# A change to a kernel

A Trainium2 kernel in raw Bass. Each change is traced through the code before it is run; then its result is given, and at the end why.

## The inputs

The reference program's inputs, by name, type and shape:

~~~text
L0_attn_x: float32 [1, 4096, 256]
L0_attn_in_ln_w: float32 [256]
L0_attn_in_ln_b: float32 [256]
L0_attn_q_ln_w: float32 [256]
L0_attn_q_ln_b: float32 [256]
L0_attn_k_ln_w: float32 [256]
L0_attn_k_ln_b: float32 [256]
L0_attn_out_ln_w: float32 [256]
L0_attn_out_ln_b: float32 [256]
L0_attn_W_in: float32 [256, 1024]
L0_attn_W_out: float32 [512, 256]
L0_attn_Wq: float32 [256, 512]
L0_attn_bq: float32 [512]
L0_attn_Wk: float32 [256, 512]
L0_attn_bk: float32 [512]
L0_attn_smear_factor: float32 [16]
L0_attn_log_scale: float32 [16]
L0_ffn_wqkv: float32 [2, 256, 1536]
L0_ffn_q_scale: float32 [2, 64]
L0_ffn_k_scale: float32 [2, 64]
L0_ffn_wo: float32 [2, 512, 256]
L0_ffn_ln_g: float32 [2, 256]
L0_ffn_ln_b: float32 [2, 256]
L0_ffn_w1: float32 [2, 256, 1364]
L0_ffn_b1: float32 [2, 1364]
L0_ffn_w2: float32 [2, 682, 256]
L0_ffn_b2: float32 [2, 256]
~~~

## The kernel

This version passes the check below. Parts that the changes do not touch are left out, as marked.

~~~python
from contextlib import ExitStack
import numpy as np
import concourse.bass as bass
from concourse import mybir
F32 = mybir.dt.float32
F32R = mybir.dt.float32r
ALU = mybir.AluOpType
ACT = mybir.ActivationFunctionType
AX_X = mybir.AxisListType.X
P = 128
D = 256
DC = D // P
TOKENS = 4096
NW = TOKENS // P
# ... lines 15 to 18 left out
MH, MD = 16, 32
ME = MH * MD
MG = ME // P
MR = P // MD
MV = MD + 1
# ... lines 24 to 54 left out
    before = np.where(i >= j, f(0), f(MASKED)).astype(f)
# ... lines 56 to 62 left out
    at, n = {}, 0
    for name, a in parts.items():
        at[name] = (n, n + a.shape[1])
# ... lines 66 to 79 left out
        self.k, self.c, self.low = k, c, low
# ... lines 81 to 83 left out
    def back(self, d):
        return Unit(self.k, self.c - d, self.low - d)
# ... lines 86 to 89 left out
class Steps:
    def __init__(self, sem, names):
        self.sem, self.names, self.next = sem, names.split(), 0
    def done(self, name):
        assert self.names[self.next] == name, (self.names[self.next], name)
        self.next = (self.next + 1) % len(self.names)
        return self.sem
    def at(self, name, unit):
        return len(self.names) * unit.number() + self.names.index(name) + 1
def build(nc, x_d, in_w, in_b, q_w, q_b, k_w, k_b, out_w, out_b, W_in, W_out, Wq, bq, Wk, bk,
# ... lines 100 to 106 left out
    with ExitStack() as ctx:
# ... lines 108 to 113 left out
        def sem(name):
            return ctx.enter_context(nc.semaphore(name))
# ... lines 116 to 130 left out
        wout_s = sb("wout_s", [P, ME // P, D])
        wqkv_s, wqkv_in = sb_halves("wqkv_s", [P, 2, DC, 3 * E])
        wo_s, wo_in = sb_halves("wo_s", [P, 2, E // P, D])
        w1_s = sb("w1_s", [P, DC, 2 * HIDP])
        w2_s = sb("w2_s", [P, HC, D])
        b1_s = [sb(f"b1_s{l}", [P, 2 * HC]) for l in range(LAYERS)]
        b2_s = sb("b2_s", [P, D])
        rot_scale = [sb(f"rot_scale{l}", [P, 4, 2, HD // 2]) for l in range(LAYERS)]
        bias_mix = sb("bias_mix", [P, 4, ME])
        out_w_s = sb("out_w_s", [P, D])
        out_b_s = sb("out_b_s", [P, D])
# ... lines 142 to 149 left out
        x_s = sb("x_s", [P, 2, D])
        xn = sb("xn", [P, 2, D])
        xh = sb("xh", [P, D])
# ... lines 153 to 158 left out
        p_lin = mix_work[:, 2 * ME:3 * ME]
        p_tanh = mix_work[:, 3 * ME:4 * ME]
        att = mix_work[:, :].rearrange("p (r g i) -> p r g i", r=MR, g=MG)
        gate = sb("gate", [P, ME])
# ... lines 163 to 166 left out
        v_mix = sb("v_mix", [P, MH, MV])
# ... lines 168 to 174 left out
        state = sb("state", [P, MG, MR * MV])
        o_den = sb("o_den", [P, 2, 2 * MR])
        o_rec = sb("o_rec", [P, 2, 2 * MR])
        stats_y = sb("stats_y", [P, 6])
        mv_y = sb("mv_y", [P, 2])
        small_y = sb("small_y", [P, 2])
        y_n = sb("y_n", [P, D])
        s_out = sb("s_out", [P, D])
# ... lines 183 to 202 left out
        x1 = sb("x1", [P, 2, D])
        x1_shift = sb("x1_shift", [P, 2, P])
        x1b = sb("x1b", [P, 2, D])
# ... lines 206 to 208 left out
        h_n = sb("h_n", [P, D])
# ... lines 210 to 213 left out
        x2 = sb("x2", [P, D])
        s_in = s_out
        x_in = y_n
        y_tanh = gel[:, 0:2, :].rearrange("p a b -> p (a b)")
        y_out = gate[:, 0:D]
        bank = [ctx.enter_context(nc.psum_tensor(f"bank{i}", [P, 512], F32)) for i in range(8)]
        mix_bank = bank[0:2]
        proj_bank = bank[2]
        att_bank = bank[3:6]
# ... lines 223 to 232 stand in the diff
        proj_act = Steps(sem("proj_act"), "halo xt q k square v qt kt")
        proj_dve = Steps(sem("proj_dve"), "xl sqsum clip cos rot knorm ql kl")
        proj_pool = Steps(sem("proj_pool"), "table other inv")
        att_pe = Steps(sem("att_pe"), "sa0 sa1 sb0 sb1 ta0 ta1 pva tb0 tb1 pvb wo")
        att_act = Steps(sem("att_act"), "ea0 ea1 eb0 ta0 ta1 eb1 pva tb0 tb1 pvb")
        att_dve = Steps(sem("att_dve"), "sa0 ma0 sa1 ma1 sb0 mb0 ra0 na0 ra1 na1 rb0 nb0 sb1 mb1 "
                        "rb1 nb1 la lb x1")
        att_pool = Steps(sem("att_pool"), "x1b")
        mlp_pe = Steps(sem("mlp_pe"), "ht g0 a0 ga w2")
        mlp_act = Steps(sem("mlp_act"), "ht g0 ga")
        mlp_dve = Steps(sem("mlp_dve"), "stat aggr var hn a0 ga x2")
        mlp_pool = Steps(sem("mlp_pool"), "rstd")
        fin_act = Steps(sem("fin_act"), "tanh")
        fin_dve = Steps(sem("fin_dve"), "u us out")
# ... lines 247 to 264 left out
        setup_pe = Steps(sem("setup_pe"), "cols vp q k b1_0 b1_1")
        setup_act = Steps(sem("setup_act"), "scale smear mix_h qkv_0 wo_0 qkv_1 wo_1")
        setup_dve = Steps(sem("setup_dve"), "cols spread bias rneg rcopy smear1 smear2 keep eps half mix_l "
# ... lines 268 to 274 left out
        QKV_CUT = {0: 0, NW: 1}
        WO_CUT = {1: 0, NW + 1: 1}
        W1_FOLD = {1: 0, NW + 2: 1}
# ... lines 278 to 281 left out
        window = lambda u: u if u.low < NW else u.back(NW)
        layer = lambda u: 0 if u.low < NW else 1
        def halved(ap):
            return ap.bitcast(F32R)
        def iterations(eng, body):
            edge = 4
            for first, last in ((0, NW), (NW, UNITS)):
# ... lines 289 to 298 left out
        def turn_bank(u, a):
            return proj_bank if u.low < NW else mix_bank[a]
        def norm_cols(n):
            return cols[:, n * DC:(n + 1) * DC]
        def streams(i):
            return (i if i.low < NW else None,
# ... lines 305 to 307 left out
                    i.back(3) if i.low >= NW + 3 else None)
        @block.sync
        def _(sp):
# ... lines 311 to 330 left out
            sp.dma_start(bias_mix[:, 2, :], everywhere(bq)).then_inc(small_loaded, 16)
            sp.dma_start(bias_mix[:, 3, :], everywhere(bk)).then_inc(small_loaded, 16)
# ... lines 333 to 335 left out
            for r in range(MR):
                sp.dma_start(smear_s[r * MD:(r + 1) * MD, :],
                             smear.rearrange("(g r) -> r g", r=MR)[r:r + 1, :].to_broadcast([MD, MG]),
# ... lines 339 to 343 left out
            def load_wqkv(l):
                sp.dma_start(wqkv_in[:, 1, :, :], wqkv[l].rearrange("(c p) n -> p c n", p=P)).then_inc(wqkv_loaded, 16)
# ... lines 346 to 360 left out
            load_wqkv(0)
# ... lines 362 to 365 left out
            def body(i):
                mix, proj, att_u, mlp_u, fin = streams(i)
                if i.low + 1 < NW:
# ... lines 369 to 373 left out
                elif i.low + 1 < UNITS and i.low + 1 >= NW:
# ... lines 375 to 377 left out
                    if n.low >= NW + 2:
                        sp.wait_ge(proj_pe.sem, proj_pe.at("xt", n.back(2)))
# ... lines 380 to 389 left out
                if proj is not None and layer(proj) == 1:
                    rows = row(window(proj))
                    sp.wait_ge(att_dve.sem, att_dve.at("x1", proj.back(2)))
                    sp.dma_start(x_res[:, proj.parity, :], x2_d[rows, :]).then_inc(res_loaded[proj.parity], 16)
# ... lines 394 to 398 left out
                if mlp_u is not None and layer(mlp_u) == 1:
                    w = window(mlp_u)
                    rows = row(w)
                    if w.low == 0:
                        sp.wait_ge(s_stored, 16 * NW)
                    sp.dma_start(s_in[:, :], s_d[rows, :]).then_inc(s_loaded, 16)
                    sp.dma_start(x_in[:, :], x_f[rows, :]).then_inc(xin_loaded, 16)
                if att_u is not None:
                    a, p = att_u, att_u.parity
                    sp.wait_ge(att_dve.sem, att_dve.at("x1", a))
                    sp.dma_start(x1_shift[1:P, p, :], x1[0:P - 1, p, P:D]).then_inc(shifted[p], 16)
                    if a.back(1).exists():
                        sp.wait_ge(mlp_dve.sem, mlp_dve.at("hn", a.back(1)))
                    if a.low + 1 < UNITS:
                        last = zero_row if a.low == NW - 1 else x1[P - 1:P, p, P:D]
                        sp.dma_start(x1_shift[0:1, 1 - p, :], last).then_inc(shifted[1 - p], 16)
                if mlp_u is not None and mlp_u.low == NW - 1:
                    sp.wait_ge(mlp_pe.sem, mlp_pe.at("ga", mlp_u))
                    load_w1(1)
                if mlp_u is not None and layer(mlp_u) == 0:
# ... lines 419 to 431 stand in the diff
                    sp.wait_ge(att_pool.sem, att_pool.at("x1b", att_u))
                    load_b2(1)
                if mlp_u is not None and mlp_u.low == NW - 1:
                    sp.wait_ge(mlp_pe.sem, mlp_pe.at("w2", mlp_u))
                    load_w2(1)
            iterations(sp, body)
            sp.wait_ge(out_stored, 16 * NW)
            sp.wait_ge(s_stored, 16 * NW)
            sp.wait_ge(x2_stored, 16 * NW)
        @block.gpsimd
        def _(pool):
# ... lines 443 to 449 left out
            pool.memset(v_mix[:, :, MD:MV], 1.0).then_inc(setup_pool, 1)
# ... lines 451 to 454 left out
            def body(i):
                mix, proj, att_u, mlp_u, fin = streams(i)
# ... lines 457 to 462 left out
                if proj is not None:
                    u, p = proj, proj.parity
# ... lines 465 to 470 left out
                    pool.tensor_tensor(rot_t[:, :, :, :],
                                       rot_s[:, p, :, :].unsqueeze(2).to_broadcast([P, 4, 2, HD // 2]),
                                       rot_scale[layer(u)][:, :, :, :], ALU.mult).then_inc(proj_pool.done("table"), 1)
                if proj is not None:
                    u = proj
# ... lines 476 to 479 left out
                    for a in range(2):
                        for s in range(2):
                            ins = pool.tensor_tensor(o5[:, a, :, s, :], r5[:, a, :, 1 - s, :],
                                                     rot_t[:, 2 + a, s, :].unsqueeze(1).to_broadcast([P, H, HD // 2]),
                                                     ALU.mult)
                    ins.then_inc(proj_pool.done("other"), 1)
                if mix is not None:
                    n = mix
                    pool.wait_ge(mix_dve.sem, mix_dve.at("max", n))
                    qk_h = qk.rearrange("p (h d) -> p h d", d=MD)
                    pool.tensor_tensor(qk_h, qk_h, qk_max[:, :].unsqueeze(2).to_broadcast([P, 2 * MH, MD]),
                                       ALU.subtract).then_inc(mix_pool.done("sub"), 1)
                if proj is not None:
                    u, p = proj, proj.parity
                    pool.wait_ge(proj_dve.sem, proj_dve.at("clip", u))
                    root(inv_norm[:, p, :], sq_clip[:, :], 2 * H).then_inc(proj_pool.done("inv"), 1)
                if mix is not None:
                    n = mix
                    pool.wait_ge(mix_dve.sem, mix_dve.at("kinv", n))
                    k_h = qk[:, ME:2 * ME].rearrange("p (h d) -> p h d", d=MD)
                    pool.tensor_tensor(k_h, k_h, k_norm[:, :].unsqueeze(2).to_broadcast([P, MH, MD]),
                                       ALU.mult).then_inc(mix_pool.done("kn"), 1)
                    pool.wait_ge(mix_act.sem, mix_act.at("kt", n))
                    pool.tensor_tensor(kT_mix[:, :, :], kT_raw[:, :, 1:P + 1],
                                       keep_s[:, :].unsqueeze(2).to_broadcast([P, MG, P]),
                                       ALU.mult).then_inc(mix_pool.done("kkeep"), 1)
# ... lines 506 to 511 stand in the diff
                    if window(att_u).low == 0:
                        pool.wait_ge(b2_loaded, 16 * (layer(att_u) + 1))
                    pool.wait_ge(att_dve.sem, att_dve.at("x1", att_u))
                    pool.tensor_tensor(x1b[:, att_u.parity, :], x1[:, att_u.parity, :], b2_s[:, :],
                                       ALU.add).then_inc(att_pool.done("x1b"), 1)
                if i.low + 1 < NW:
                    norm2(i.back(-1))
                if mix is not None:
                    pool.wait_ge(mix_pe.sem, mix_pe.at("o1", mix))
                    pool.tensor_tensor(state[:, :, :], state[:, :, :],
                                       whole_decay.unsqueeze(2).to_broadcast([P, MG, MR * MV]),
                                       ALU.mult).then_inc(mix_pool.done("sdec"), 1)
                if mix is not None:
# ... lines 525 to 531 stand in the diff
                        pool.wait_ge(s_stored, 16 * n.number())
                    pool.wait_ge(mix_pool.sem, mix_pool.at("yw", n))
                    pool.tensor_tensor(s_out[:, :], y_n[:, :], out_b_s[:, :], ALU.add)\
                        .then_inc(mix_pool.done("s"), 1)
            def norm1(n):
# ... lines 537 to 543 left out
        def _(act):
# ... lines 545 to 575 left out
            def body(i):
                mix, proj, a, m, f = streams(i)
                if i.low in QKV_CUT:
                    cut_qkv(QKV_CUT[i.low])
                if proj is not None:
                    act.wait_ge(proj_pe.sem, proj_pe.at("xt", proj))
                    if proj.back(1).exists():
                        act.wait_ge(proj_dve.sem, proj_dve.at("xl", proj.back(1)))
                    if window(proj).low > 0:
# ... lines 585 to 588 left out
                    act.wait_ge(proj_act.sem, proj_act.at("halo", proj))
                    copy(halved(xT[:, 0, :, 1:P + 1]), proj_bank[:, 0:D].rearrange("p (c t) -> p c t", c=DC))\
                        .then_inc(proj_act.done("xt"), 1)
                if mix is not None:
                    act.wait_ge(mix_pe.sem, mix_pe.at("xt", mix))
                    copy(halved(xhT[:, 0, :, :]), mix_bank[0][:, 0:D].rearrange("p (c t) -> p c t", c=DC))\
                        .then_inc(mix_act.done("xt"), 1)
                if f is not None:
                    act.wait_ge(mlp_dve.sem, mlp_dve.at("x2", f))
                    act.activation(y_tanh, x2[:, :], ACT.Tanh, scale=0.5).then_inc(fin_act.done("tanh"), 1)
                if a is not None:
                    exps("a0", a)
                if proj is not None:
                    act.wait_ge(proj_pe.sem, proj_pe.at("q", proj))
# ... lines 603 to 606 left out
                if proj is not None:
                    act.wait_ge(proj_pe.sem, proj_pe.at("k", proj))
                    copy(raw[:, E:2 * E], proj_bank[:, :]).then_inc(proj_act.done("k"), 1)
                if m is not None:
                    act.wait_ge(mlp_pe.sem, mlp_pe.at("ht", m))
                    copy(hT_n[:, :, :], mlp_bank[1][:, 0:D].rearrange("p (c t) -> p c t", c=DC))\
                        .then_inc(mlp_act.done("ht"), 1)
                if proj is not None:
                    act.wait_ge(proj_act.sem, proj_act.at("k", proj))
# ... lines 616 to 619 left out
                if mix is not None:
                    act.wait_ge(mix_pool.sem, mix_pool.at("sub", mix))
                    act.activation(qk, qk, ACT.Exp).then_inc(mix_act.done("exp"), 1)
                if a is not None:
                    exps("b1", a)
                if mix is not None:
                    act.wait_ge(mix_dve.sem, mix_dve.at("p", mix))
                    act.activation(p_tanh, p_lin, ACT.Tanh, scale=0.5).then_inc(mix_act.done("tanh"), 1)
# ... lines 628 to 642 left out
                if mix is not None:
                    act.wait_ge(mix_pe.sem, mix_pe.at("kt", mix))
                    if mix.low > 0:
                        copy(kT_raw[:, :, 0:1], kT_raw[:, :, P:P + 1]).then_inc(mix_act.done("halo"), 1)
                    else:
                        copy(kT_raw[:, :, 0:1], zero_col[:, :].unsqueeze(1).to_broadcast([P, MG, 1]))\
                            .then_inc(mix_act.done("halo"), 1)
                    act.wait_ge(mix_act.sem, mix_act.at("halo", mix))
                    copy(kT_raw[:, :, 1:P + 1], mix_bank[0][:, :].rearrange("p (g i) -> p g i", g=MG))\
                        .then_inc(mix_act.done("kt"), 1)
                if mix is not None:
                    act.wait_ge(mix_pe.sem, mix_pe.at("qt", mix))
                    copy(qT_mix[:, :, :], mix_bank[1][:, :].rearrange("p (g i) -> p g i", g=MG))\
                        .then_inc(mix_act.done("qt"), 1)
# ... lines 657 to 666 left out
                if a is not None:
                    act.wait_ge(att_pe.sem, att_pe.at("pvb", a))
                    copy(halved(oT[:, 0, 2:4, :]), att_bank[0][:, 0:2 * P].rearrange("p (b i) -> p b i", b=2))\
                        .then_inc(att_act.done("pvb"), 1)
                if proj is not None:
                    act.wait_ge(proj_pe.sem, proj_pe.at("v", proj))
                    if a is not None:
                        act.wait_ge(att_pe.sem, att_pe.at("pvb", a))
                    copy(v_loc[:, proj.parity, :], proj_bank[:, :]).then_inc(proj_act.done("v"), 1)
                if proj is not None:
                    act.wait_ge(proj_pe.sem, proj_pe.at("qt", proj))
                    copy(halved(qT[:, 0, :, :]), turn_bank(proj, 0)[:, :].rearrange("p (g i) -> p g i", g=HP))\
                        .then_inc(proj_act.done("qt"), 1)
                if proj is not None:
                    act.wait_ge(proj_pe.sem, proj_pe.at("kt", proj))
# ... lines 682 to 686 left out
                if mix is not None:
                    act.wait_ge(mix_pe.sem, mix_pe.at("gt", mix))
                    copy(goT, mix_bank[0][:, :].rearrange("p (g i) -> p g i", g=MG))\
                        .then_inc(mix_act.done("gt"), 1)
            iterations(act, body)
        @block.vector
        def _(dve):
# ... lines 694 to 713 left out
            def norm2(n):
# ... lines 715 to 718 left out
                dve.tensor_scalar(xn[:, p, :], x_s[:, p, :], mv_x[:, 0:1], small_x[:, 1:2],
                                  ALU.subtract, ALU.mult).then_inc(norm_dve.done("xn"), 1)
                dve.tensor_scalar(small_x[:, 2:3], mv_x[:, 1:2], small_x[:, 1:2], small_x[:, 1:2],
                                  ALU.mult, ALU.mult).then_inc(norm_dve.done("sq"), 1)
# ... lines 723 to 725 left out
            def norm3(n):
                p = n.parity
                dve.wait_ge(norm_pool.sem, norm_pool.at("rstd2", n))
                if n.back(1).exists():
                    dve.wait_ge(mix_pe.sem, mix_pe.at("xt", n.back(1)))
                dve.tensor_scalar(xh[:, :], xn[:, p, :], small_x[:, 3:4], None, ALU.mult)\
                   .then_inc(norm_dve.done("xh"), 1)
            def scores(step, a, b):
# ... lines 734 to 745 left out
                dve.tensor_scalar(neg_max[:, 2 * s:2 * s + 2], row_max[:, 2 * s:2 * s + 2], -QK_SCALE, None,
                                  ALU.mult).then_inc(att_dve.done("m" + step), 1)
# ... lines 748 to 757 left out
            def heads(ap):
                return ap.rearrange("p (h d) -> p h d", d=MD)
            def mix_read(mix, g):
# ... lines 761 to 764 left out
                dve.wait_ge(mix_pe.sem, mix_pe.at("o" + k, mix))
                dve.scalar_tensor_tensor(den, b[:, :, MD], 2.0, q_eps[:, g * MR:(g + 2) * MR],
                                         ALU.mult, ALU.add).then_inc(mix_dve.done("den" + k), 1)
# ... lines 768 to 776 left out
            def state_add(mix, g):
                k = str(g // 2)
                b = mix_bank[g // 2][:, 0:2 * MR * MV].rearrange("p (g c) -> p g c", g=2)
                dve.wait_ge(mix_pe.sem, mix_pe.at("st" + k, mix))
                dve.wait_ge(mix_pool.sem, mix_pool.at("sdec", mix))
                for r in range(MR):
                    rows, cols = slice(r * MD, (r + 1) * MD), slice(r * MV, (r + 1) * MV)
                    ins = dve.tensor_tensor(state[rows, g:g + 2, cols], b[rows, :, cols],
                                            state[rows, g:g + 2, cols], ALU.add)
                ins.then_inc(mix_dve.done("st" + k), 1)
            def decay_scores(mix, r):
                b = mix_bank[r % 2][:, :].rearrange("p (g i) -> p g i", g=MG)
                dve.wait_ge(mix_pe.sem, mix_pe.at(f"s{r}", mix))
                dve.tensor_tensor(att[:, r, 0:MG // 2, :], b[:, 0:MG // 2, :], decay[:, r, :, :], ALU.mult)
                dve.tensor_tensor(att[:, r, MG // 2:MG, :], b[:, MG // 2:MG, :],
                                  causal.unsqueeze(1).to_broadcast([P, MG // 2, P]), ALU.mult)\
                   .then_inc(mix_dve.done(f"s{r}"), 1)
            def hidden_tail(m):
                bias = b1_s[layer(m)]
                dve.wait_ge(mlp_act.sem, mlp_act.at("ga", m))
                for j in range(4, HC):
                    ins = dve.scalar_tensor_tensor(hid[:, j, :], mlp_bank[0][:, (j - 2) * P:(j - 1) * P],
                                                   bias[:, j:j + 1], gel[:, j, :], ALU.add, ALU.mult)
# ... lines 800 to 806 left out
            dve.tensor_copy(bias_mix[:, 0, :], bank[0][:, :])
            dve.tensor_copy(bias_mix[:, 1, :], bank[1][:, :])
            dve.wait_ge(setup_pe.sem, setup_pe.at("k", ONCE))
            dve.tensor_tensor(bias_mix[:, 2, :], bank[2][:, :], bias_mix[:, 2, :], ALU.add)
            dve.tensor_tensor(bias_mix[:, 3, :], bank[3][:, :], bias_mix[:, 3, :], ALU.add)\
               .then_inc(setup_dve.done("bias"), 1)
            for l in range(LAYERS):
                ins = dve.tensor_scalar(rot_scale[l][:, 2:4, 0, :], rot_scale[l][:, 0:2, 1, :], -1.0, None, ALU.mult)
# ... lines 815 to 819 left out
            dve.tensor_scalar(smear_s[:, :], smear_s[:, :], 1.0, None, ALU.add).then_inc(setup_dve.done("smear1"), 1)
# ... lines 821 to 823 left out
            dve.tensor_scalar(keep_s[:, :], smear_s[:, :], -1.0, 1.0, ALU.mult, ALU.add)\
               .then_inc(setup_dve.done("keep"), 1)
            dve.tensor_scalar(head_eps[:, :], head_scale[:, :], 2 * EPS, None, ALU.mult)\
               .then_inc(setup_dve.done("eps"), 1)
            dve.tensor_scalar(out_w_s[:, :], out_w_s[:, :], 0.5, None, ALU.mult)
            dve.tensor_scalar(out_b_s[:, :], out_b_s[:, :], 0.5, None, ALU.mult)\
# ... lines 830 to 832 left out
            def low(w, w_in, c, scale):
                return dve.scalar_tensor_tensor(halved(w[:, 1, c, :]), w_in[:, 1, c, :], norm_cols(scale)[:, c:c + 1],
                                                w[:, 0, c, :], ALU.mult, ALU.subtract)
# ... lines 836 to 840 left out
            def cut_qkv(l):
                dve.wait_ge(setup_act.sem, setup_act.at(f"qkv_{l}", ONCE))
                dve.tensor_tensor(halved(wqkv_s[:, 1, :, :]), wqkv_in[:, 1, :, :], wqkv_s[:, 0, :, :], ALU.subtract)\
                   .then_inc(setup_dve.done(f"qkv_{l}"), 1)
            def cut_wo(l):
                dve.wait_ge(setup_act.sem, setup_act.at(f"wo_{l}", ONCE))
                dve.tensor_tensor(halved(wo_s[:, 1, :, :]), wo_in[:, 1, :, :], wo_s[:, 0, :, :], ALU.subtract)\
                   .then_inc(setup_dve.done(f"wo_{l}"), 1)
            def low_out(a, first, name, steps):
                dve.wait_ge(att_act.sem, att_act.at(name, a))
                dve.tensor_tensor(halved(oT[:, 1, first:first + 2, :]),
                                  att_bank[0][:, 0:2 * P].rearrange("p (b i) -> p b i", b=2),
                                  oT[:, 0, first:first + 2, :], ALU.subtract).then_inc(att_dve.done(steps), 1)
            def low_turned(u, name, done, halves, b):
                dve.wait_ge(proj_act.sem, proj_act.at(name, u))
                dve.tensor_tensor(halved(halves[:, 1]), b[:, :].rearrange("p (g i) -> p g i", g=HP), halves[:, 0],
                                  ALU.subtract).then_inc(proj_dve.done(done), 1)
            def low_x(xt, b):
                return dve.tensor_tensor(halved(xt[:, 1, :, :]), b[:, 0:D].rearrange("p (c t) -> p c t", c=DC),
                                         xt[:, 0, :, :], ALU.subtract)
            def fold(l):
                at = NORM_ROWS + l * 2 * HC
                dve.wait_ge(setup_pe.sem, setup_pe.at(f"b1_{l}", ONCE))
                dve.tensor_tensor(b1_s[l][:, :], proj_bank[:, 0:2 * HC], cols[:, at:at + 2 * HC], ALU.add)\
                   .then_inc(setup_dve.done(f"b1_{l}"), 1)
                for c in range(DC):
                    ins = dve.tensor_scalar(w1_s[:, c, :], w1_s[:, c, :], norm_cols(6 + 2 * l)[:, c:c + 1],
                                            None, ALU.mult)
                ins.then_inc(setup_dve.done(f"w1_{l}"), 1)
            def body(i):
                mix, u, a, m, f = streams(i)
                nxt = i.back(-1) if i.low + 1 < NW else None
                if i.low in QKV_CUT:
                    cut_qkv(QKV_CUT[i.low])
                if i.low in W1_FOLD:
                    fold(W1_FOLD[i.low])
                if u is not None:
                    dve.wait_ge(proj_act.sem, proj_act.at("xt", u))
                    low_x(xT[:, :, :, 1:P + 1], proj_bank).then_inc(proj_dve.done("xl"), 1)
# ... lines 880 to 885 stand in the diff
                    dve.wait_ge(shifted[m.parity], 32 * (m.turn() + 1))
                    dve.bn_stats(stats_h[:, 0:6], x1[:, m.parity, 0:P])
                    dve.bn_stats(stats_h[:, 6:12], x1_shift[:, m.parity, :]).then_inc(mlp_dve.done("stat"), 1)
                    dve.wait_ge(mlp_dve.sem, mlp_dve.at("stat", m))
                    pace()
                    dve.bn_aggr(mv_h[:, :], stats_h[:, :]).then_inc(mlp_dve.done("aggr"), 1)
                    dve.wait_ge(mlp_dve.sem, mlp_dve.at("aggr", m))
                    dve.tensor_scalar(small_h[:, 0:1], mv_h[:, 1:2], EPS, None, ALU.add)\
# ... lines 894 to 896 left out
                if m is not None:
                    dve.wait_ge(mlp_pool.sem, mlp_pool.at("rstd", m))
                    dve.tensor_scalar(h_n[:, 0:P], x1[:, m.parity, 0:P], mv_h[:, 0:1], small_h[:, 1:2],
                                      ALU.subtract, ALU.mult)
                    dve.tensor_scalar(h_n[:, P:D], x1_shift[:, m.parity, :], mv_h[:, 0:1], small_h[:, 1:2],
                                      ALU.subtract, ALU.mult).then_inc(mlp_dve.done("hn"), 1)
# ... lines 903 to 905 left out
                if mix is not None:
                    dve.wait_ge(mix_pe.sem, mix_pe.at("q", mix))
                    dve.tensor_tensor(qk[:, 0:ME], mix_bank[0][:, :], bias_mix[:, 2, :], ALU.add)\
# ... lines 909 to 912 left out
                if f is not None:
                    w = window(f)
                    dve.wait_ge(fin_act.sem, fin_act.at("tanh", w))
                    if w.back(1).exists():
                        dve.wait_ge(out_stored, 16 * w.number())
                    dve.scalar_tensor_tensor(y_out[:, :], y_tanh, 1.0, x2[:, :], ALU.add, ALU.mult)\
# ... lines 919 to 921 left out
                    dve.tensor_tensor(y_out[:, :], y_out[:, :], s_in[:, :], ALU.mult)\
# ... lines 923 to 925 left out
                    dve.tensor_tensor(y_out[:, :], y_out[:, :], x_in[:, :], ALU.add)\
                       .then_inc(fin_dve.done("out"), 1)
                if mix is not None:
                    dve.wait_ge(mix_pe.sem, mix_pe.at("k", mix))
                    dve.tensor_tensor(qk[:, ME:2 * ME], mix_bank[1][:, :], bias_mix[:, 3, :], ALU.add)\
                       .then_inc(mix_dve.done("k"), 1)
                    dve.wait_ge(mix_dve.sem, mix_dve.at("k", mix))
                    dve.tensor_reduce(qk_max[:, :], heads(qk), AX_X, ALU.max).then_inc(mix_dve.done("max"), 1)
                if u is not None:
                    dve.wait_ge(proj_act.sem, proj_act.at("square", u))
                    dve.tensor_reduce(sq_sum[:, :], rot[:, :].rearrange("p (h d) -> p h d", d=HD), AX_X, ALU.add)\
                       .then_inc(proj_dve.done("sqsum"), 1)
                    dve.wait_ge(proj_dve.sem, proj_dve.at("sqsum", u))
                    dve.tensor_scalar(sq_clip[:, :], sq_sum[:, :], 1e-24, None, ALU.max)\
                       .then_inc(proj_dve.done("clip"), 1)
# ... lines 941 to 950 stand in the diff
                if mix is not None:
                    dve.wait_ge(mix_act.sem, mix_act.at("exp", mix))
                    dve.tensor_reduce(qk_sum[:, :], heads(qk), AX_X, ALU.add).then_inc(mix_dve.done("sum"), 1)
                    dve.wait_ge(mix_dve.sem, mix_dve.at("sum", mix))
                    dve.tensor_tensor(k_norm[:, :], qk_sum[:, MH:2 * MH], head_scale[:, :], ALU.mult)\
                       .then_inc(mix_dve.done("kscale"), 1)
                    dve.wait_ge(mix_dve.sem, mix_dve.at("kscale", mix))
# ... lines 958 to 963 stand in the diff
                    four = lambda ap: ap.rearrange("p (a h d) -> p a h d", a=2, h=H)
                    dve.wait_ge(proj_pool.sem, proj_pool.at("table", u))
                    dve.tensor_tensor(four(rot[:, :]), four(raw[:, :]),
                                      rot_t[:, 0:2, :, :].rearrange("p a s f -> p a (s f)").unsqueeze(2)
                                      .to_broadcast([P, 2, H, HD]), ALU.mult).then_inc(proj_dve.done("cos"), 1)
                    dve.wait_ge(proj_pool.sem, proj_pool.at("other", u))
                    dve.wait_ge(proj_dve.sem, proj_dve.at("cos", u))
                    dve.tensor_tensor(rot[:, :], rot[:, :], rot_other[:, :], ALU.add)\
# ... lines 972 to 974 left out
                if a is not None:
                    low_out(a, 0, "pva", "la")
                if mix is not None:
                    dve.wait_ge(mix_pool.sem, mix_pool.at("kkeep", mix))
                    for g in range(MG):
                        ins = dve.scalar_tensor_tensor(kT_mix[:, g, :], kT_raw[:, g, 0:P], smear_s[:, g:g + 1],
                                                       kT_mix[:, g, :], ALU.mult, ALU.add)
                    ins.then_inc(mix_dve.done("ksmear"), 1)
                if u is not None:
# ... lines 984 to 986 left out
                    dve.tensor_tensor(k_h, k_h, inv_norm[:, u.parity, H:2 * H].unsqueeze(2).to_broadcast([P, H, HD]),
                                      ALU.mult).then_inc(proj_dve.done("knorm"), 1)
                if m is not None:
# ... lines 990 to 992 left out
                    for j in range(4):
                        ins = dve.scalar_tensor_tensor(hid[:, j, :], mlp_bank[1][:, j * P:(j + 1) * P],
                                                       bias[:, j:j + 1], gel[:, j, :], ALU.add, ALU.mult)
                    ins.then_inc(mlp_dve.done("a0"), 1)
                if m is not None and mix is None:
                    hidden_tail(m)
                if mix is not None:
                    dve.wait_ge(mix_pe.sem, mix_pe.at("kb", mix))
                    dve.tensor_tensor(heads(k_dec[:, :]), heads(mix_bank[1][:, :]),
# ... lines 1002 to 1018 stand in the diff
                if m is not None and mix is not None:
                    hidden_tail(m)
                if nxt is not None:
                    norm1(nxt)
                if a is not None:
# ... lines 1024 to 1029 left out
                    dve.tensor_tensor(x1[:, a.parity, :], att_bank[1][:, 0:D], res[:, a.parity, :], ALU.add)\
                       .then_inc(att_dve.done("x1"), 1)
                if mix is not None:
                    mix_read(mix, 0)
                if nxt is not None:
# ... lines 1035 to 1044 stand in the diff
                    dve.wait_ge(mlp_pe.sem, mlp_pe.at("w2", m))
                    dve.wait_ge(att_pool.sem, att_pool.at("x1b", m))
                    if layer(m) == 1:
                        dve.wait_ge(x2_stored, 16 * NW)
                    elif m.back(1).exists():
                        dve.wait_ge(x2_stored, 16 * m.number())
                    dve.tensor_tensor(x2[:, :], mlp_bank[1][:, 0:D], x1b[:, m.parity, :], ALU.add)\
                       .then_inc(mlp_dve.done("x2"), 1)
                if mix is not None:
                    b = mix_bank[1][:, 0:D]
                    dve.wait_ge(mix_pe.sem, mix_pe.at("wout", mix))
                    dve.bn_stats(stats_y[:, :], b).then_inc(mix_dve.done("ystat"), 1)
                    dve.wait_ge(mix_dve.sem, mix_dve.at("ystat", mix))
                    pace()
                    dve.bn_aggr(mv_y[:, :], stats_y[:, :]).then_inc(mix_dve.done("yaggr"), 1)
# ... lines 1060 to 1068 stand in the diff
            def mm(out, lhsT, rhs, first, last):
                return pe.matmul(out, lhsT, rhs, start=first, stop=last)
            def mm3(out, left, right, first, last):
                for n, (a, b) in enumerate(((1, 0), (0, 1), (0, 0))):
                    ins = pe.matmul(out, halved(left[:, a]), halved(right[:, b]), start=first and n == 0,
# ... lines 1074 to 1122 left out
            def mix_linear(mix, step, b, w, col):
                for c in range(DC):
                    ins = mm3(b[:, :], xhT[:, :, c, :], w[:, :, c, col:col + ME], c == 0, c == DC - 1)
                ins.then_inc(mix_pe.done(step), 1)
            def proj_linear(u, step, col):
# ... lines 1128 to 1130 left out
                ins.then_inc(proj_pe.done(step), 1)
# ... lines 1132 to 1137 left out
            def out_projection(a):
                if window(a).low == 0:
                    pe.wait_ge(setup_dve.sem, setup_dve.at(f"wo_{layer(a)}", ONCE))
                pe.wait_ge(att_dve.sem, att_dve.at("lb", a))
                for g in range(HP):
                    ins = mm3(att_bank[1][:, 0:D], oT[:, :, g, :], wo_s[:, :, g, :], g == 0, g == HP - 1)
                ins.then_inc(att_pe.done("wo"), 1)
            def turn_q(u):
# ... lines 1146 to 1152 stand in the diff
            def turn_k(u):
                if u.low < NW:
                    pe.wait_ge(proj_dve.sem, proj_dve.at("ql", u))
                pe.wait_ge(proj_dve.sem, proj_dve.at("knorm", u))
                transposes(turn_bank(u, 1), [rot[:, E + g * P:E + (g + 1) * P] for g in range(HP)])\
                    .then_inc(proj_pe.done("kt"), 1)
            def mlp_out(m, first, last):
                if first == 0:
                    if window(m).low == 0:
                        pe.wait_ge(w2_loaded, 16 * W2_DMAS * (layer(m) + 1))
                    pe.wait_ge(mlp_dve.sem, mlp_dve.at("a0", m))
                if last > 4:
                    pe.wait_ge(mlp_dve.sem, mlp_dve.at("ga", m))
                for j in range(first, last):
                    ins = mm(mlp_bank[1][:, 0:D], hid[:, j, :], w2_s[:, j, :], j == 0, j == HC - 1)
                if last == HC:
                    ins.then_inc(mlp_pe.done("w2"), 1)
            def mix_scores(mix, r):
                steps, name = [(mix_act, "kt"), (mix_dve, "kdec"), (mix_dve, "s0"), (mix_dve, "s1")][r]
                pe.wait_ge(steps.sem, steps.at(name, mix))
                rows = slice(r * MD, (r + 1) * MD)
                for g in range(MG):
                    ins = mm(mix_bank[r % 2][:, g * P:(g + 1) * P], kT_mix[rows, g, :], qT_mix[rows, g, :],
                             True, True)
                ins.then_inc(mix_pe.done(f"s{r}"), 1)
            def mix_out(mix, k):
                for g in (2 * k, 2 * k + 1):
                    q_g = qT_dec[:, g, :] if g < MG // 2 else qT_mix[:, g, :]
                    at = (g % 2) * MR * MV
                    mm(mix_bank[k][:, at:at + MR * MV], q_g, state[:, g, :], True, False)
                    for r in range(MR):
                        ins = mm(mix_bank[k][:, at + r * MV:at + (r + 1) * MV], att[:, r, g, :],
                                 v_mix[:, g * MR + r, :], False, r == MR - 1)
                ins.then_inc(mix_pe.done(f"o{k}"), 1)
            def body(i):
# ... lines 1188 to 1190 left out
                if u is not None:
# ... lines 1192 to 1197 left out
                    if u.back(1).exists():
                        if u.low <= NW:
# ... lines 1200 to 1202 left out
                    transposes(proj_bank, [src[:, u.parity, c * P:(c + 1) * P] for c in range(DC)])\
                        .then_inc(proj_pe.done("xt"), 1)
                if mix is not None:
                    pe.wait_ge(norm_dve.sem, norm_dve.at("xh", mix))
                    if mix.back(1).exists():
                        pe.wait_ge(mix_act.sem, mix_act.at("gt", mix.back(1)))
                    transposes(mix_bank[0], [xh[:, c * P:(c + 1) * P] for c in range(DC)])\
                        .then_inc(mix_pe.done("xt"), 1)
                if a is not None:
                    pe.wait_ge(proj_dve.sem, proj_dve.at("kl", a))
                    if a.back(1).exists():
                        pe.wait_ge(att_dve.sem, att_dve.at("lb", a.back(1)))
# ... lines 1215 to 1219 left out
                if u is not None:
                    if window(u).low == 0:
                        pe.wait_ge(setup_dve.sem, setup_dve.at(f"qkv_{layer(u)}", ONCE))
                    pe.wait_ge(proj_dve.sem, proj_dve.at("xl", u))
# ... lines 1224 to 1228 left out
                if mix is not None:
                    pe.wait_ge(mix_dve.sem, mix_dve.at("xl", mix))
                    mix_linear(mix, "q", mix_bank[0], wq_s, 0)
                if u is not None:
                    pe.wait_ge(proj_act.sem, proj_act.at("q", u))
# ... lines 1234 to 1240 stand in the diff
                    if m.back(1).exists():
                        pe.wait_ge(mlp_dve.sem, mlp_dve.at("x2", m.back(1)))
                    transposes(mlp_bank[1], [h_n[:, c * P:(c + 1) * P] for c in range(DC)])\
                        .then_inc(mlp_pe.done("ht"), 1)
# ... lines 1245 to 1249 left out
                if mix is not None:
                    pe.wait_ge(mix_dve.sem, mix_dve.at("q", mix))
                    mix_linear(mix, "v", mix_bank[0], win_s, 0)
                if a is not None:
                    att_turn("a1", a, att_bank[1])
                if mix is not None:
                    pe.wait_ge(mix_dve.sem, mix_dve.at("k", mix))
                    mix_linear(mix, "p", mix_bank[1], win_s, ME)
# ... lines 1258 to 1270 left out
                if mix is not None:
                    pe.wait_ge(mix_act.sem, mix_act.at("exp", mix))
                    pe.wait_ge(mix_dve.sem, mix_dve.at("p", mix))
                    transposes(mix_bank[1], [qk[:, g * P:(g + 1) * P] for g in range(MG)])\
                        .then_inc(mix_pe.done("qt"), 1)
                if mix is not None:
                    pe.wait_ge(mix_pool.sem, mix_pool.at("kn", mix))
                    pe.wait_ge(mix_dve.sem, mix_dve.at("v", mix))
                    transposes(mix_bank[0], [qk[:, ME + g * P:ME + (g + 1) * P] for g in range(MG)])\
                        .then_inc(mix_pe.done("kt"), 1)
# ... lines 1281 to 1298 left out
                if mix is not None:
                    pe.wait_ge(mix_dve.sem, mix_dve.at("ksmear", mix))
                    pe.wait_ge(mix_act.sem, mix_act.at("qt", mix))
                    transposes(mix_bank[1], [kT_mix[:, g, :] for g in range(MG)]).then_inc(mix_pe.done("kb"), 1)
# ... lines 1303 to 1306 left out
                if m is not None and mix is None:
                    mlp_out(m, 0, 4)
# ... lines 1309 to 1312 left out
                if mix is not None:
                    for r in range(MR // 2, MR):
# ... lines 1315 to 1319 left out
                if mix is not None:
                    pe.wait_ge(mix_pool.sem, mix_pool.at("qdec", mix))
                    if mix.back(1).exists():
                        pe.wait_ge(mix_dve.sem, mix_dve.at("st1", mix.back(1)))
                    pe.wait_ge(mix_dve.sem, mix_dve.at("s3", mix))
                    mix_out(mix, 0)
                if m is not None and mix is not None:
                    mlp_out(m, 0, 3)
# ... lines 1328 to 1336 stand in the diff
                        for g in (2 * k, 2 * k + 1):
                            at = (g % 2) * MR * MV
# ... lines 1339 to 1344 stand in the diff
                    transposes(mix_bank[0], [go[:, g * P:(g + 1) * P] for g in range(MG)])\
                        .then_inc(mix_pe.done("gt"), 1)
                if m is not None:
                    mlp_out(m, 5, HC)
                if mix is not None:
                    pe.wait_ge(mix_act.sem, mix_act.at("gt", mix))
                    pe.wait_ge(mix_dve.sem, mix_dve.at("st1", mix))
                    for g in range(MG):
                        ins = mm(mix_bank[1][:, 0:D], goT[:, g, :], wout_s[:, g, :], g == 0, g == MG - 1)
                    ins.then_inc(mix_pe.done("wout"), 1)
# ... lines 1355 to 1358 left out
def kernel(**inputs):
# ... lines 1360 to 1370 left out
    out = nc.dram_tensor("out_0", [1, TOKENS, D], F32, kind="ExternalOutput").ap()
# ... lines 1372 to 1374 left out
~~~

## The check

Each version is built for the chip and then run in the instruction-level simulator with its race detector on. The run must end, and the outputs must be finite and agree with the reference within bounds. A version can fail by a data race, a semaphore race, a deadlock, NaN or inf, wrong values, a read of memory that it has not written, or a refusal by the build. The simulator fills memory that was never written with NaN and refuses most reads of bytes that still belong to an earlier tile. The race detector takes semaphore waits and drains, with what follows from them, as order. Queue order serves between TensorE's matmuls and transposes, except in the row-tile case below; on another engine it does not order a compute instruction's write after an earlier compute instruction's read, whatever the distance. It also counts as data races, when nothing orders them, two engines on one PSUM bank and 32-partition quadrant, reads included; two matmuls from different row tiles of one tiling mode into one bank and quadrant; and two Pool instructions in which different Q7 cores both read or both write the same 16 partitions, the cores being counted from each operand's start partition. A wait on an engine's compute instruction covers its earlier compute instructions. Most reads of SBUF or PSUM bytes last written under another tensor's name are refused, padding included.

## Change 1, to the kernel above

~~~diff
--- before.py
+++ after.py
@@ -223,10 +223,11 @@
         mlp_bank = bank[6:8]
         mix_pe = Steps(sem("mix_pe"), "xt q k v p qt kt kb s0 s1 s2 s3 o0 o1 st0 st1 gt wout")
         mix_act = Steps(sem("mix_act"), "xt exp tanh halo kt qt gt")
-        mix_dve = Steps(sem("mix_dve"), "xl q k max v p sum kscale kinv qeps ksmear kdec gate "
+        mix_dve = Steps(sem("mix_dve"), "xl q k max p sum kscale kinv qeps v ksmear kdec "
                         "s0 s1 s2 s3 den0 rec0 o0 go0 den1 rec1 o1 go1 st0 st1 "
-                        "ystat yaggr yvar yn")
-        mix_pool = Steps(sem("mix_pool"), "sub kn kkeep qdec sdec yrstd yw s")
+                        "ystat yaggr yvar")
+        y_dve = Steps(sem("y_dve"), "yn")
+        mix_pool = Steps(sem("mix_pool"), "sub kn kkeep qdec gatep gate sdec yrstd yw s")
         norm_dve = Steps(sem("norm_dve"), "stat aggr var xn sq var2 xh")
         norm_pool = Steps(sem("norm_pool"), "rstd rstd2")
         proj_pe = Steps(sem("proj_pe"), "xt q k v qt kt")
@@ -419,13 +420,13 @@
                     rows = row(mlp_u)
                     sp.wait_ge(mlp_dve.sem, mlp_dve.at("x2", mlp_u))
                     sp.dma_start(x2_d[rows, :], x2[:, :]).then_inc(x2_stored, 16)
+                if proj is not None and proj.low == NW - 1:
+                    sp.wait_ge(proj_pe.sem, proj_pe.at("v", proj))
+                    load_wqkv(1)
                 if mix is not None:
                     rows = row(mix)
                     sp.wait_ge(mix_pool.sem, mix_pool.at("s", mix))
                     sp.dma_start(s_d[rows, :], s_out[:, :]).then_inc(s_stored, 16)
-                if proj is not None and proj.low == NW - 1:
-                    sp.wait_ge(proj_pe.sem, proj_pe.at("v", proj))
-                    load_wqkv(1)
                 if att_u is not None and att_u.low == NW - 1:
                     sp.wait_ge(att_pe.sem, att_pe.at("wo", att_u))
                     load_wo(1)
@@ -506,6 +507,10 @@
                     pool.wait_ge(mix_act.sem, mix_act.at("qt", n))
                     pool.tensor_tensor(qT_dec[:, :, :], qT_mix[:, 0:MG // 2, :], query_decay,
                                        ALU.mult).then_inc(mix_pool.done("qdec"), 1)
+                    pool.wait_ge(mix_act.sem, mix_act.at("tanh", n))
+                    pool.tensor_tensor(gate[:, :], p_tanh, p_lin, ALU.mult).then_inc(mix_pool.done("gatep"), 1)
+                    pool.wait_ge(mix_pool.sem, mix_pool.at("gatep", n))
+                    pool.tensor_tensor(gate[:, :], gate[:, :], p_lin, ALU.add).then_inc(mix_pool.done("gate"), 1)
                 if i.low + 1 < NW:
                     norm1(i.back(-1))
                 if att_u is not None:
@@ -525,7 +530,7 @@
                     n = mix
                     pool.wait_ge(mix_dve.sem, mix_dve.at("yvar", n))
                     root(small_y[:, 1:2], small_y[:, 0:1], 1).then_inc(mix_pool.done("yrstd"), 1)
-                    pool.wait_ge(mix_dve.sem, mix_dve.at("yn", n))
+                    pool.wait_ge(y_dve.sem, y_dve.at("yn", n))
                     pool.tensor_tensor(y_n[:, :], y_n[:, :], out_w_s[:, :], ALU.mult)\
                         .then_inc(mix_pool.done("yw"), 1)
                     if n.back(1).exists():
@@ -880,6 +885,11 @@
                 if mix is not None:
                     dve.wait_ge(mix_act.sem, mix_act.at("xt", mix))
                     low_x(xhT, mix_bank[0]).then_inc(mix_dve.done("xl"), 1)
+                if 1 <= i.low <= NW:
+                    y = i.back(1)
+                    dve.wait_ge(mix_pool.sem, mix_pool.at("yrstd", y))
+                    dve.tensor_scalar(y_n[:, :], mix_bank[1][:, 0:D], mv_y[:, 0:1], small_y[:, 1:2], ALU.subtract, ALU.mult)\
+                       .then_inc(y_dve.done("yn"), 1)
                 if a is not None:
                     scores("a0", a, att_bank[0])
                 if m is not None:
@@ -941,10 +951,6 @@
                 if a is not None:
                     scores("b1", a, att_bank[2])
                 if mix is not None:
-                    dve.wait_ge(mix_pe.sem, mix_pe.at("v", mix))
-                    dve.tensor_tensor(v_mix[:, :, 0:MD], heads(mix_bank[0][:, :]), heads(bias_mix[:, 0, :]),
-                                      ALU.add).then_inc(mix_dve.done("v"), 1)
-                if mix is not None:
                     dve.wait_ge(mix_pe.sem, mix_pe.at("p", mix))
                     dve.tensor_tensor(p_lin, mix_bank[1][:, :], bias_mix[:, 1, :], ALU.add)\
                        .then_inc(mix_dve.done("p"), 1)
@@ -958,6 +964,10 @@
                     dve.reciprocal(k_norm[:, :], k_norm[:, :]).then_inc(mix_dve.done("kinv"), 1)
                     dve.tensor_tensor(q_eps[:, :], qk_sum[:, 0:MH], head_eps[:, :], ALU.mult)\
                        .then_inc(mix_dve.done("qeps"), 1)
+                if mix is not None:
+                    dve.wait_ge(mix_pe.sem, mix_pe.at("v", mix))
+                    dve.tensor_tensor(v_mix[:, :, 0:MD], heads(mix_bank[0][:, :]), heads(bias_mix[:, 0, :]),
+                                      ALU.add).then_inc(mix_dve.done("v"), 1)
                 if a is not None:
                     weigh("b1", a)
                 if u is not None:
@@ -1002,17 +1012,16 @@
                                       key_decay.unsqueeze(2).to_broadcast([P, MH, MD]), ALU.mult)\
                        .then_inc(mix_dve.done("kdec"), 1)
                 if mix is not None:
-                    dve.wait_ge(mix_act.sem, mix_act.at("tanh", mix))
-                    dve.scalar_tensor_tensor(gate[:, :], p_tanh, 1.0, p_lin, ALU.add, ALU.mult)\
-                       .then_inc(mix_dve.done("gate"), 1)
-                if a is not None:
-                    low_out(a, 2, "pvb", "lb")
-                if mix is not None:
                     decay_scores(mix, 0)
                 if u is not None:
                     low_turned(u, "qt", "ql", qT, turn_bank(u, 0))
                 if mix is not None:
-                    for r in range(1, MR):
+                    decay_scores(mix, 1)
+                if a is not None:
+                    low_out(a, 2, "pvb", "lb")
+                if mix is not None:
+                    dve.wait_ge(mix_pool.sem, mix_pool.at("gate", mix))
+                    for r in range(2, MR):
                         decay_scores(mix, r)
                 if u is not None:
                     low_turned(u, "kt", "kl", kT[:, :, :, u.parity, :], turn_bank(u, 1))
@@ -1035,10 +1044,10 @@
                     norm2(nxt)
                 if mix is not None:
                     mix_read(mix, 2)
+                if mix is not None:
+                    state_add(mix, 0)
                 if nxt is not None:
                     norm3(nxt)
-                if mix is not None:
-                    state_add(mix, 0)
                 if mix is not None:
                     state_add(mix, 2)
                 if m is not None:
@@ -1060,9 +1069,6 @@
                     dve.wait_ge(mix_dve.sem, mix_dve.at("yaggr", mix))
                     dve.tensor_scalar(small_y[:, 0:1], mv_y[:, 1:2], EPS, None, ALU.add)\
                        .then_inc(mix_dve.done("yvar"), 1)
-                    dve.wait_ge(mix_pool.sem, mix_pool.at("yrstd", mix))
-                    dve.tensor_scalar(y_n[:, :], b, mv_y[:, 0:1], small_y[:, 1:2], ALU.subtract, ALU.mult)\
-                       .then_inc(mix_dve.done("yn"), 1)
             iterations(dve, body)
         @block.tensor
         def _(pe):
@@ -1146,7 +1152,7 @@
                 if u.low < NW:
                     pe.wait_ge(proj_act.sem, proj_act.at("v", u))
                 if u.low == NW:
-                    pe.wait_ge(mix_dve.sem, mix_dve.at("yn", u.back(1)))
+                    pe.wait_ge(y_dve.sem, y_dve.at("yn", u.back(1)))
                 pe.wait_ge(proj_dve.sem, proj_dve.at("rot", u))
                 transposes(turn_bank(u, 0), [rot[:, g * P:(g + 1) * P] for g in range(HP)])\
                     .then_inc(proj_pe.done("qt"), 1)
@@ -1234,7 +1240,7 @@
                     proj_linear(u, "k", E)
                 if mix is not None:
                     if mix.back(1).exists():
-                        pe.wait_ge(mix_dve.sem, mix_dve.at("yn", mix.back(1)))
+                        pe.wait_ge(y_dve.sem, y_dve.at("yn", mix.back(1)))
                     mix_linear(mix, "k", mix_bank[1], wk_s, 0)
                 if m is not None:
                     pe.wait_ge(mlp_dve.sem, mlp_dve.at("hn", m))
@@ -1328,9 +1334,7 @@
                 if mix is not None:
                     mix_out(mix, 1)
                 if m is not None and mix is not None:
-                    mlp_out(m, 3, 5)
-                if m is not None and mix is None:
-                    mlp_out(m, 4, 5)
+                    mlp_out(m, 3, 4)
                 if mix is not None:
                     for k in range(2):
                         pe.wait_ge(mix_dve.sem, mix_dve.at(f"o{k}", mix))
@@ -1339,6 +1343,8 @@
                             ins = mm(mix_bank[k][:, at:at + MR * MV], k_dec[:, g * P:(g + 1) * P],
                                      v_mix[:, g * MR:(g + 1) * MR, :].rearrange("p h d -> p (h d)"), True, True)
                         ins.then_inc(mix_pe.done(f"st{k}"), 1)
+                if m is not None:
+                    mlp_out(m, 4, 5)
                 if mix is not None:
                     pe.wait_ge(mix_dve.sem, mix_dve.at("st0", mix))
                     pe.wait_ge(mix_dve.sem, mix_dve.at("go1", mix))
~~~

### Trace

1. Hunks in order.
- H1: `mix_dve` is renamed and reordered: `v` moves after `qeps`, `gate` and `yn` leave. `y_dve` is new with one step. `mix_pool` gains `gatep gate`.
- H2: on SP, `load_wqkv(1)` goes ahead of the `s` wait.
- H3: Pool gets two `gate` multiplies/adds over `p_tanh`, `p_lin`.
- H4: Pool `yw` waits on `y_dve`.
- H5: DVE `yn` of the previous unit moves to the front of the next iteration (`mix_bank[1]`, `mv_y`, `small_y`, `y_n`).
- H6, H7: DVE `v` moves after `qeps`.
- H8: DVE `gate` goes, `lb` moves behind `s1`, a `gate` wait stands before `s2`.
- H9: `state_add(mix, 0)` moves before `norm3`.
- H10: the old `yn` is removed.
- H11, H12: PE waits move to `y_dve`.
- H13, H14: `mlp_out` pieces are recut around the state matmuls.

2. Step names against emission order, since `done` asserts it. DVE now emits xl, q, k, max, p, sum, kscale, kinv, qeps, v, ksmear, kdec, s0, s1, s2, s3, then den0 to go0, den1 to go1, st0, st1, ystat, yaggr, yvar. The new string reads the same. Pool emits sub, kn, kkeep, qdec, gatep, gate, sdec, yrstd, yw, s, also equal. No printed line still asks `mix_dve` for `gate` or `yn`. Lines 768 to 776 of `mix_read` are left out; nothing is assumed of them.

3. Trip counts of `yn`. At i=0 `1 <= i.low <= NW` is false. At i=1 it serves unit 0, `y_dve.at("yn")` is 1, and one increment gives 1. At i=17, unit 16, value 17. At i=32, unit 31, value 32. That is 32 executions for 32 mix units, so every wait has its increment.

4. Does the postponed `yn` close a cycle? SP in iteration i blocks on `s(i)`; Pool blocks in `yw(i)`; both need DVE at the front of i+1. Ahead of `yn` there, DVE waits for `proj_act` `xt(i+1)` and `mix_act` `xt(i+1)`. The second needs `xh(i+1)`, which `norm3(nxt)` produces in DVE iteration i; Pool runs `norm1` and `norm2` of i+1 before its `yrstd(i)`. Also needed is `gt(i)` by ACT, already in iteration i. For the input rows, the `if i.low + 1 < NW` block of SP stands ahead of the `s` wait. DVE's wait `mix_pool.at("yrstd", y)` is met before Pool blocks. No edge returns to Pool or SP of i+1.

5. The turn i=31 to 32. DVE at 32 first runs `cut_qkv(1)`, needing `setup_act` `qkv_1`, hence the load. Would SP, held at `s(31)`, ever issue it? H2 puts `load_wqkv(1)` ahead, after `proj_pe.at("v", proj)` for unit 31, which PE reaches in its own iteration 31. The cycle is avoided exactly there.

6. The layer 1 input for `xt(32)`: could it be `x_res`, loaded by SP in iteration 32, after `s(31)`? The branch `elif i.low + 1 < UNITS and i.low + 1 >= NW` prepares unit i+1 and, for `n.low >= NW + 2`, guards reuse by `proj_pe.at("xt", n.back(2))`, so a tile that `xt` reads is filled one iteration early. `x_res` is guarded by `att_dve` `x1`, the residual's reader. The name of `src` is left out, but the printed guards point away from a cycle. `load_wo(1)` comes at i=32 with `mix` None, so no `s` wait of that iteration stands before it; the `s(31)` wait does, but `WO_CUT` puts its cut only at `NW + 1`, behind `yn(31)`.

7. `mix_bank[1]` holds `wout(i)` longer. Its next writer is `k(i+1)` on PE, which waits `y_dve.at("yn", mix.back(1))`. After unit 31 `turn_q` at `u.low == NW` waits `yn(31)` and `turn_k` follows on the same queue. The small tiles are next: `bn_aggr(i+1)` rewrites `mv_y` after waiting `wout(i+1)`, which PE issued after its `yn(i)` wait, so the DVE read is ordered. Pool's rewrite of `small_y` waits `yvar(i+1)`. `y_n` itself is overwritten after `yrstd(i)`, which Pool completes behind `s(i-1)`; a wait covers earlier instructions. The DMA into `x_in` waits for all `s_stored`.

8. Pool's gate. (tanh + 1)·lin equals tanh·lin + lin, and both operands are fp32 SBUF, so PSUM is not touched; the Trainium skill on GPSIMD forbids only that memory. `gatep` waits `tanh(n)`, and ACT's tanh waited DVE's `p(n)`, covering `p_lin` and DVE's `go1(n-1)` read of the old `gate`. The add waits `gatep`, settling its read-after-write. All operands start at partition 0, so each core keeps its own rows.

9. `att` covers `mix_work` as four runs of 512: r=2 lands on `p_lin`, r=3 on `p_tanh`. DVE waits `mix_pool.at("gate", mix)` before r=2, so both Pool reads are over. Runs 0 and 1 are outside them. If they carry `qk`, its PE readers precede `s0` and `s1` on PE, and Pool's `kn` was awaited by `kt`. DVE's later `go` reads of `gate` come after that wait.

10. Can DVE hang on `gate`? Pool needs kkeep, qdec, `qt` and `tanh`. ACT issues tanh, kt, qt in order, fed by PE's qt and kt. Nothing of DVE beyond `ksmear` is required.

11. `v` later: its PSUM source `mix_bank[0]` is next written by `kt`, which waits `mix_dve.at("v", mix)`. Before `v`, DVE needs only p, exp and its own steps; PE's `p` and `qt` do not wait for `v`. `v_mix` readers wait `s3`, after `v`.

12. `lb` behind s0, `ql`, s1. PE's `out_projection` waits `lb`; if PE placed it before `mix_scores(mix, 1)` or `turn_q`, DVE and PE would block on each other. The calls are in lines 1303 to 1319, mostly left out. What prints is that scores 2 and 3 follow at 1313, and DVE keeps `lb` ahead of s2. The order is not decidable, so no failure follows. Data are safe: `att_bank[0]` is rewritten only after `lb(a.back(1))`.

13. `mlp_out`: with mix the pieces are 0-3, 3-4, 4-5, 5-HC; without, 0-4, 4-5, 5-HC. Each j occurs once. Piece 3-4 waits no `ga`, but `hid[:, 3]` belongs to `a0`, awaited by the first piece. `ga` comes from `hidden_tail`, before `mix_read`, so `o0` and `o1` do not depend on 4-5. The bank is separate from the state matmuls.

14. `state_add(mix, 0)` before `norm3`: it needs `st0` (PE after `o0`) and `sdec`. Pool runs `norm2` ahead of `sdec`, fed by DVE's `norm2(nxt)`, which is earlier. No loop.

15. Weighing: the printed lines yield no fault. The riskiest new access is the late `mix_bank[1]` read, closed by PE's `y_dve` wait; the riskiest order, at i=32, is closed by the moved `load_wqkv(1)`. The remaining doubt is a deadlock through the unseen place of `out_projection`. The forecast is a pass.

Verdict before the run: it passes the check (chance of passing: 80 in 100).

### Result

The version passed the check.

## Why change 1 passed

A near version deadlocked:

~~~text
DeadlockException: Deadlock detected!
simulate(): machine quiescent with 19 timeline(s) still parked — deadlock:
  core 0 I-1868: parked on SemWait { wait: SyncWait { sync_type: semaphore, id: 137, ant_name: Some("wqkv_loaded"), wait_mode: sem_ge_imm, wait_value: Some(32), wait_reg: None }, receive_overhead_ns: 8 }
  core 0 I-280: parked on SemWait { wait: SyncWait { sync_type: semaphore, id: 104, ant_name: Some("mix_pool"), wait_mode: sem_ge_imm, wait_value: Some(320), wait_reg: None }, receive_overhead_ns: 0 }
[cut]
~~~

From that version to this one:

~~~diff
--- before.py
+++ after.py
@@ -421,11 +421,11 @@
                     sp.wait_ge(mlp_dve.sem, mlp_dve.at("x2", mlp_u))
                     sp.dma_start(x2_d[rows, :], x2[:, :]).then_inc(x2_stored, 16)
+                if proj is not None and proj.low == NW - 1:
+                    sp.wait_ge(proj_pe.sem, proj_pe.at("v", proj))
+                    load_wqkv(1)
                 if mix is not None:
                     rows = row(mix)
                     sp.wait_ge(mix_pool.sem, mix_pool.at("s", mix))
                     sp.dma_start(s_d[rows, :], s_out[:, :]).then_inc(s_stored, 16)
-                if proj is not None and proj.low == NW - 1:
-                    sp.wait_ge(proj_pe.sem, proj_pe.at("v", proj))
-                    load_wqkv(1)
                 if att_u is not None and att_u.low == NW - 1:
                     sp.wait_ge(att_pe.sem, att_pe.at("wo", att_u))
~~~

The riskiest point is the turn from i=31 to i=32. `yn` of unit 31 now runs in DVE's iteration 32, behind `cut_qkv(1)`, which waits `setup_act.at(f"qkv_{l}", ONCE)` with l=1. Pool's `yw` waits `y_dve.at("yn", n)`, and SP waits `mix_pool.at("s", mix)` in iteration 31. With ten `mix_pool` steps that wait is 10·31+9+1 = 320, the value in the near version's message.

The near version had `load_wqkv(1)` behind that wait. The other parked wait is `wqkv_loaded` at 32. Its owner is not printed; likely it is ACT's `cut_qkv(1)`, whose body is left out. The cycle is then SP on `s`, Pool on `yn`, DVE on `qkv_1`, ACT on the load, and the load on SP.

The moved block breaks it. SP waits only `proj_pe.at("v", proj)` for unit 31, issues the load, and then blocks on `s`. In the kernel before the change the old order was harmless, because DVE emitted `yn` at the end of the same iteration, before `cut_qkv(1)`.

The deciding rule comes from the code: each queue runs in order, so a load must stand ahead of any wait that depends on it. The message shows two of the parked waits, and the moved block is all that differs between the two versions.

On a chip. No chip run of this version is shown, and a pass in the simulator leaves that open.

The trace in hindsight. The forecast was right. Step 5 decided it: it found the dependence of DVE's iteration 32 on the load and the SP order that avoids the cycle. One word of step 1 is false: `mix_dve` is not renamed, it keeps its name and only its list of steps changes. 

Step 6 guessed at `src`, whose lines are left out, and step 12 left the place of `out_projection` open. The pass settles both in the simulator: neither blocks. Step 4 did not mention `fold(0)`, which also stands ahead of `yn` at i=1; the pass shows that it does not block either. Steps 2 and 9 hold on recount: `att` run 2 begins at column 1024, where `p_lin` begins.

To carry over. When an operation is postponed into the next loop iteration, list every wait that now stands ahead of it there, including those of special trips such as a weight switch, and check that no queue must pass a wait on the postponed result before it supplies them.
